# A change to a kernel

A Trainium2 kernel in raw Bass. Each change is traced through the code before it is run; then its result is given, and at the end why.

## The inputs

From the reference program:

~~~python
kernel_name = 'mk_flamingo_gated_d4_seqx_r4_60af94'
~~~

The reference program's inputs, by name, type and shape:

~~~text
x: float32 [8, 256, 256]
ctx_1024: float32 [8, 256, 256]
mask_Bx1xSxS2_bf0: bool [8, 1, 256, 256]
mask_Bx1xS2_ik1: int32 [8, 1, 256]
g_xattn: float32 [4]
g_ffn: float32 [4]
L0_xattn_Wq: float32 [256, 256]
L0_xattn_bq: float32 [256]
L0_xattn_Wk: float32 [256, 256]
L0_xattn_bk: float32 [256]
L0_xattn_Wv: float32 [256, 256]
L0_xattn_bv: float32 [256]
L0_xattn_Wo: float32 [256, 256]
L0_xattn_bo: float32 [256]
L0_ffn_Wg: float32 [256, 8]
L0_ffn_W1: float32 [8, 256, 1024]
L0_ffn_b1: float32 [8, 1024]
L0_ffn_W2: float32 [8, 1024, 256]
L0_ffn_b2: float32 [8, 256]
L0_ffn_Ws1: float32 [256, 1024]
L0_ffn_bs1: float32 [1024]
L0_ffn_Ws2: float32 [1024, 256]
L0_ffn_bs2: float32 [256]
L1_xattn_Wv: float32 [16, 16]
L1_xattn_Wk: float32 [16, 16]
L1_xattn_Wq: float32 [16, 16]
L1_xattn_Wo: float32 [256, 256]
L1_xattn_bo: float32 [256]
L1_ffn_W1: float32 [4, 256, 1024]
L1_ffn_b1: float32 [4, 1024]
L1_ffn_W2: float32 [4, 1024, 256]
L1_ffn_b2: float32 [4, 256]
L1_ffn_Wg: float32 [256, 4]
L1_ffn_bg: float32 [4]
L2_xattn_wq_w: float32 [256, 256]
L2_xattn_wq_b: float32 [256]
L2_xattn_wk_w: float32 [256, 256]
L2_xattn_wk_b: float32 [256]
L2_xattn_wv_w: float32 [256, 256]
L2_xattn_wv_b: float32 [256]
L2_xattn_wo_w: float32 [256, 256]
L2_xattn_wo_b: float32 [256]
L2_xattn_ln_g: float32 [256]
L2_xattn_ln_b: float32 [256]
L2_ffn_q_node_w: float32 [15, 256]
L2_ffn_q_node_b: float32 [15]
L2_ffn_q_w1: float32 [16, 256, 64]
L2_ffn_q_b1: float32 [16, 64]
L2_ffn_q_w2: float32 [16, 64, 256]
L2_ffn_q_b2: float32 [16, 256]
L2_ffn_k_node_w: float32 [15, 256]
L2_ffn_k_node_b: float32 [15]
L2_ffn_k_w1: float32 [16, 256, 64]
L2_ffn_k_b1: float32 [16, 64]
L2_ffn_k_w2: float32 [16, 64, 256]
L2_ffn_k_b2: float32 [16, 256]
L2_ffn_v_node_w: float32 [15, 256]
L2_ffn_v_node_b: float32 [15]
L2_ffn_v_w1: float32 [16, 256, 64]
L2_ffn_v_b1: float32 [16, 64]
L2_ffn_v_w2: float32 [16, 64, 256]
L2_ffn_v_b2: float32 [16, 256]
L3_xattn_Wq: float32 [256, 256]
L3_xattn_bq: float32 [256]
L3_xattn_Wk: float32 [256, 256]
L3_xattn_bk: float32 [256]
L3_xattn_Wv: float32 [256, 256]
L3_xattn_bv: float32 [256]
L3_xattn_Wo: float32 [256, 256]
L3_xattn_bo: float32 [256]
L3_xattn_g0: float32 [256]
L3_xattn_beta0: float32 [256]
L3_ffn_router_w: float32 [8, 256]
L3_ffn_router_b: float32 [8]
L3_ffn_w1: float32 [8, 256, 1024]
L3_ffn_b1: float32 [8, 1024]
L3_ffn_w2: float32 [8, 1024, 256]
L3_ffn_b2: float32 [8, 256]
L3_ffn_gamma: float32 [256]
L3_ffn_beta: float32 [256]
~~~

## The kernel

This version passes the check below. Parts that the changes do not touch are left out, as marked.

~~~python
from contextlib import ExitStack
import concourse.bass as bass
from concourse import mybir
P = 128
NBATCH, SEQ, D = 8, 256, 256
T = NBATCH * SEQ
NT = T // P
BLK = 512
NB = T // BLK
KD = D // P
H, HD = 16, 16
GH = P // HD
F = 1024
NF = F // P
E0, E1 = 9, 4
NLEAF, LEAFW, DEPTH, TREES = 16, 64, 4, 3
# ... lines 17 to 19 left out
BIG = 1.0e30
ALU = mybir.AluOpType
ACT = mybir.ActivationFunctionType
AXX = mybir.AxisListType.X
# ... lines 24 to 28 left out
ds = bass.ds
# ... lines 30 to 35 left out
NCOLS = sum(n for _, n in COLS.values())
# ... lines 37 to 44 stand in the diff
NPAIR = NLEAF // 2
# ... lines 46 to 52 stand in the diff
T_CHOSEN, T_PLACED, T_STEPS = 12, 35, 38
def wait(eng, sem, value):
    if not isinstance(value, int) or value > 0:
        eng.wait_ge(sem, value)
def decoder_kernel(nc, a, out):
    ctx = ExitStack()
    with ctx:
# ... lines 60 to 68 left out
        def psem(name):
            phase_sems.append(nc.alloc_semaphore(name=name))
            return phase_sems[-1]
# ... lines 72 to 76 left out
        xnT = sb("xnT", [P, KD, T])
        ctxT = sb("ctxT", [P, KD, T])
        wbuf = sb("wbuf", [P, 3, 4096])
        hbuf = sb("hbuf", [P, 4096])
        vbuf = sb("vbuf", [P, 4096])
# ... lines 82 to 90 left out
        xs = sb("xs", [P, 2, D])
        ts = sb("ts", [P, 2, D])
# ... lines 93 to 108 left out
        ident = sb("ident", [P, P])
# ... lines 110 to 114 left out
        rank = sb("rank", [P, E0 - 1])
        logit = sb("logit", [P, NT, E0 - 1])
        rt = sb("rt", [P, 3, NT, E0 - 1])
# ... lines 118 to 120 left out
        step_exp = sb("step_exp", [P, TREES * TSTEPS], I32)
# ... lines 122 to 129 left out
        ps = ctx.enter_context(nc.psum_tensor("ps", [P, 8, 512], F32))
# ... lines 131 to 134 left out
        w1 = [wbuf[:, s, 0:2048].rearrange("p (k f) -> p k f", k=KD) for s in range(3)]
        w2 = [wbuf[:, s, 2048:4096].rearrange("p (f d) -> p f d", f=NF) for s in range(3)]
# ... lines 137 to 172 left out
            def __init__(self, name, per, w=2):
                self.per, self.w = per, w
                self.link = psem(name + "_link")
                self.rstd = psem(name + "_rstd")
                self.centred = psem(name + "_centred")
# ... lines 178 to 229 left out
        def transpose_pair(pe, bank, src):
            for k in range(KD):
                for t in range(2):
                    ins = pe.transpose(ps[:, bank, k * SEQ + t * P:k * SEQ + (t + 1) * P], src[:, t, k * P:(k + 1) * P], ident[:, :])
            return ins
# ... lines 235 to 237 left out
        def phase_setup():
            cst = psem("cst")
# ... lines 240 to 247 left out
            with nc.Block() as block:
# ... lines 249 to 266 left out
                def _(pool):
# ... lines 268 to 279 left out
                    zeros = rt[:, 0, :, :].rearrange("p a b -> p (a b)")
# ... lines 281 to 312 left out
                def _(pe):
                    pe.wait_ge(cst, 4)
                    with pe.Fori(0, NB) as blk:
                        for u in range(2):
# ... lines 317 to 320 left out
                            wait(pe, kept[2 * u + 1], blk)
                            transpose_pair(pe, 2 * u + 1, prob[:, u].rearrange("p a b s -> p (a b) s")).then_inc(turned, 1)
        def phase_heads(l, sync_tail):
# ... lines 324 to 346 left out
            link = psem(n + "link")
# ... lines 348 to 351 left out
            va = [vbuf[:, i * 1024:(i + 1) * 1024].rearrange("p (t h c) -> p t h c", t=2, h=H) for i in range(2)]
            PT = wbuf[:, 1:3, :].rearrange("p a (b h s) -> p (a b) h s", h=2, s=SEQ)
# ... lines 354 to 361 stand in the diff
                b, rest = divmod(unit - AT[kind], UNITS)
                if rest or not 0 <= b < NBATCH or (kind in ("K0", "K1", "Q0", "Q1") and b % 2):
# ... lines 364 to 398 left out
            with nc.Block() as block:
# ... lines 400 to 403 left out
                def _(pool):
# ... lines 405 to 425 left out
                    def below_diagonal(b, k):
                        g, kt, p = st_tile(k)
# ... lines 428 to 782 left out
            h_full = psem(n + "h_full")
            h_in = psem(n + "h_in")
# ... lines 785 to 789 left out
            g_full = psem(n + "g_full")
            g_in = psem(n + "g_in")
# ... lines 792 to 799 left out
            link = psem(n + "link")
            tabled = psem(n + "tabled")
            expw = psem(n + "expw")
            cst = psem(n + "cst")
            sent = psem(n + "sent")
# ... lines 805 to 810 left out
            t_full = psem(n + "t_full")
# ... lines 812 to 824 left out
            second = nc.alloc_sbuf_tensor_at(f"{n}second", [P, n_exp, NF * D], F32, offset=places["wbuf"] + 2 * 4 * 4096)
# ... lines 826 to 829 left out
            def hidden(f):
                return ps[:, f % 4, 0:FINE]
# ... lines 832 to 834 left out
            def ring(eng, step):
                for s in range(2 * FIRST):
                    step(s, s % 2, s // 2, False)
                with eng.Fori(FIRST, pairs) as i:
                    for v in range(2):
                        step(i * 2 + v, v, i, False)
                step(steps - 1, 0, pairs, True)
# ... lines 842 to 856 left out
                    def step(ins):
                        count[0] += 1
                        ins.then_inc(link, 1)
                        dve.wait_ge(link, count[0])
# ... lines 861 to 981 left out
                    def ring_step(s, v, k, last):
                        dve.wait_ge(y_full[v], k + 1)
                        dve.wait_ge(y_st[v], k * 16)
                        dve.wait_ge(ld_b[v], k * 32 + 32)
                        dve.tensor_tensor(y_sb[v], ps[:, 4 + v, 0:D], b2_sb[:, v, :], ALU.add).then_inc(y_out[v], 1)
# ... lines 987 to 1117 left out
                    def rows_in(s):
                        act.wait_ge(g_full, s + 1)
                        act.activation(xgT, ps[:, 6, 0:KD * FINE].rearrange("p (k t) -> p k t", k=KD), ACT.Identity).then_inc(g_in, 1)
                    def ring_step(s, v, k, last):
                        act.wait_ge(ld_b[v], k * 32 + 32)
                        for f in range(NF):
                            act.wait_ge(h_full, (s + lead) * NF + (f + 1))
                            act.activation(hs[:, f, :], hidden(f), func, bias=b1_sb[:, v, f:f + 1]).then_inc(h_in, 1)
                        if not last:
                            rows_in(s + 1)
# ... lines 1128 to 1213 left out
                    def rows_T(v, k):
                        pe.wait_ge(ld_g[v], k * 16 + 16)
                        for kk in range(KD):
                            ins = pe.transpose(ps[:, 6, kk * FINE:(kk + 1) * FINE], xg_sb[v][:, kk * P:(kk + 1) * P], ident[:, :])
                        ins.then_inc(g_full, 1)
# ... lines 1219 to 1282 left out
            h_full = psem(n + "h_full")
            h_in = psem(n + "h_in")
# ... lines 1285 to 1287 left out
            g_full = psem(n + "g_full")
            g_in = psem(n + "g_in")
# ... lines 1290 to 1297 left out
            link = psem(n + "link")
            tabled = psem(n + "tabled")
            cst = psem(n + "cst")
            sent = psem(n + "sent")
# ... lines 1302 to 1306 left out
            t_full = psem(n + "t_full")
# ... lines 1308 to 1323 left out
            def hidden(f):
                return ps[:, f % 4, 0:FINE]
# ... lines 1326 to 1328 left out
            def ring(eng, step):
                for s in range(2 * FIRST):
                    step(s, s % 2, s // 2, False)
                with eng.Fori(FIRST, pairs) as i:
                    for v in range(2):
                        step(i * 2 + v, v, i, False)
                step(steps - 1, 0, pairs, True)
# ... lines 1336 to 1350 left out
                    def step(ins):
                        count[0] += 1
                        ins.then_inc(link, 1)
                        dve.wait_ge(link, count[0])
# ... lines 1355 to 1441 left out
                    def ring_step(s, v, k, last):
                        dve.wait_ge(y_full[v], k + 1)
                        dve.wait_ge(y_st[v], k * 16)
                        dve.wait_ge(ld_b[v], k * 32 + 32)
                        dve.tensor_tensor(y_sb[v], ps[:, 4 + v, 0:D], b2_sb[:, v, :], ALU.add).then_inc(y_out[v], 1)
# ... lines 1447 to 1547 left out
                    def rows_in(s):
                        act.wait_ge(g_full, s + 1)
                        act.activation(xgT, ps[:, 6, 0:KD * FINE].rearrange("p (k t) -> p k t", k=KD), ACT.Identity).then_inc(g_in, 1)
                    def ring_step(s, v, k, last):
                        act.wait_ge(ld_b[v], k * 32 + 32)
                        for f in range(NF):
                            act.wait_ge(h_full, s * NF + (f + 1))
                            act.activation(hs[:, f, :], hidden(f), func, bias=b1_sb[:, v, f:f + 1]).then_inc(h_in, 1)
                        if not last:
                            rows_in(s + 1)
# ... lines 1558 to 1618 left out
                    def rows_T(v, k):
                        pe.wait_ge(ld_g[v], k * 16 + 16)
                        for kk in range(KD):
                            ins = pe.transpose(ps[:, 6, kk * FINE:(kk + 1) * FINE], xg_sb[v][:, kk * P:(kk + 1) * P], ident[:, :])
                        ins.then_inc(g_full, 1)
# ... lines 1624 to 1795 left out
        class Single:
            def __init__(self, n):
                self.s_full = psem(n + "s_full")
                self.maxed = psem(n + "maxed")
                self.e_in = psem(n + "e_in")
                self.p_full = psem(n + "p_full")
                self.p_in = psem(n + "p_in")
# ... lines 1803 to 1817 left out
            def exps(self, act, blk, from_psum):
                for u in range(2):
                    for qt in range(2):
# ... lines 1821 to 1823 left out
                        act.activation(dst, src, ACT.Exp, bias=negmax[:, u, qt, 0:1], accum_out=rowsum[:, u, qt, 0:1]).then_inc(self.e_in, 1)
            def turned(self, act, blk):
                for u in range(2):
                    act.wait_ge(self.p_full, blk * 2 + (u + 1))
                    act.activation(probT[:, u].rearrange("p a b -> p (a b)"), ps[:, 6 + u, :], ACT.Identity).then_inc(self.p_in, 1)
# ... lines 1829 to 1836 stand in the diff
            counted = psem(n + "counted")
            cst = psem(n + "cst")
            r_full = psem(n + "r_full")
            r_in = psem(n + "r_in")
            ld_leafm = psem(n + "ld_leafm")
# ... lines 1842 to 1857 stand in the diff
            t_in = psem(n + "t_in")
            o_full = psem(n + "o_full")
            o_in = psem(n + "o_in")
            rg = psem(n + "rg")
# ... lines 1862 to 1868 stand in the diff
                return hbuf[:, o:o + w]
            decs, chA, chB = (hb(i * LT * NLEAF, LT * NLEAF).rearrange("p (t l) -> p t l", l=NLEAF) for i in range(3))
            o = 3 * LT * NLEAF
            chosen, s1, s2, tmp = (hb(o + i * LT * NPAIR, LT * NPAIR) for i in range(4))
            o += 4 * LT * NPAIR
            pq, pn, pa, pb = (hb(o + i * PT, PT) for i in range(4))
            flags = hb(o + 4 * PT, 2 * LT).rearrange("p (t f) -> p t f", f=2)
            upper, ones = oT[:, 0, 0:P], oT[:, 0, P:2 * P]
            stepno = dec[:, :, :, :].rearrange("p a b c -> p (a b c)")[:, 0:TSTEPS]
# ... lines 1878 to 1910 stand in the diff
                    count = [0]
                    def step(ins):
# ... lines 1913 to 1918 stand in the diff
                    nb = small[:, E1:].unsqueeze(1).broadcast_to([P, NT // 2, TREES * NODES])
# ... lines 1920 to 1932 left out
                    first, second = src[:, :, 0::2], src[:, :, 1::2]
                    by_tree = lambda x, e: x.rearrange("p (t e) -> p t e", e=e)
                    step(dve.tensor_tensor(by_tree(chosen, NPAIR), first, second, ALU.add))
                    assert count[0] == T_CHOSEN, count[0]
                    step(dve.tensor_reduce(flags[:, :, 0], first, AXX, ALU.add))
                    step(dve.tensor_reduce(flags[:, :, 1], second, AXX, ALU.add))
                    dve.wait_ge(r_in, NT // 2)
                    per_tok = flags.rearrange("p (t r) f -> p t (r f)", t=NT)
                    step(dve.tensor_copy(vbuf[:, 0:(NT - 1) * ROW].rearrange("p (t d) -> p t d", d=ROW)[:, :, D:ROW], per_tok[:, 0:NT - 1, :]))
                    step(dve.tensor_copy(x_row(NT - 1)[:, D:ROW], per_tok[:, NT - 1, :]))
                    dve.wait_ge(counted, 1)
                    by_tile = lambda x: x.rearrange("p (t e) -> p t e", e=PT)
                    before, total = ps[:, 6, 0:NT * PT], ps[:, 7, 0:NT * PT]
                    step(dve.tensor_copy(s1, total))
                    src, dst, sh = s1, s2, 1
                    while sh < NT:
                        dve.tensor_copy(by_tile(dst)[:, 0:sh, :], by_tile(src)[:, 0:sh, :])
                        step(dve.tensor_tensor(by_tile(dst)[:, sh:, :], by_tile(src)[:, sh:, :], by_tile(src)[:, 0:NT - sh, :], ALU.add))
                        src, dst, sh = dst, src, 2 * sh
# ... lines 1952 to 1960 stand in the diff
                        dve.tensor_copy(by_tree(dst, NPAIR)[:, :, 0:sh], by_tree(src, NPAIR)[:, :, 0:sh])
                        step(dve.tensor_tensor(by_tree(dst, NPAIR)[:, :, sh:], by_tree(src, NPAIR)[:, :, sh:], by_tree(src, NPAIR)[:, :, 0:NPAIR - sh], ALU.add))
# ... lines 1963 to 1966 left out
                    step(dve.tensor_tensor(tmp, chosen, place, ALU.mult))
# ... lines 1968 to 1996 stand in the diff
                            for qt in range(2):
                                dve.wait_ge(at.s_full, blk * 4 + (2 * u + qt + 1))
                                dve.tensor_reduce(negmax[:, u, qt, 0:1], ps[:, 2 * u + qt, 0:SEQ], AXX, ALU.max, negate=True).then_inc(at.maxed, 1)
# ... lines 2000 to 2014 left out
                        wait(dve, n_full, blk * 2)
# ... lines 2016 to 2071 stand in the diff
                    pool.wait_ge(link, T_PLACED)
                    pool.wait_ge(zeroed, 48)
                    for r in range(TREES):
                        for t in range(NT):
                            pool.indirect_dma_start(a[f"xt{r}"], bass.IndirectOffsetOnAxis(rowt[:, t * TREES + r:t * TREES + r + 1], 0),
                                                    x_row(t), None).then_inc(sent[r], 16)
# ... lines 2078 to 2117 stand in the diff
                                act.wait_ge(t_full, blk * 4 + (2 * i + u + 1))
                                act.activation(dst[:, :, u * SEQ:(u + 1) * SEQ], ps[:, 2 * i + u, :].rearrange("p (k t) -> p k t", k=KD),
                                               ACT.Identity, scale=(1.0 if i else D ** -0.5)).then_inc(t_in, 1)
# ... lines 2121 to 2126 left out
                def _(pe):
# ... lines 2128 to 2134 left out
                    for j in range(NT // 2):
                        wait(pe, r_in, max(0, j - 3))
# ... lines 2137 to 2141 left out
                    pe.wait_ge(link, T_CHOSEN)
# ... lines 2143 to 2187 stand in the diff
                        at.turn(pe, blk)
                        pe.wait_ge(got_v[blk], 64)
                        wait(pe, o_in, blk * 2)
                        for u in range(2):
                            pe.wait_ge(at.p_in, blk * 2 + (u + 1))
# ... lines 2193 to 2199 stand in the diff
                    norm_T(NB - 1)
# ... lines 2201 to 2470 left out
            h_full, h_in = psem(n + "h_full"), psem(n + "h_in")
            y_full, y_in = psem(n + "y_full"), psem(n + "y_in")
# ... lines 2473 to 2571 left out
        def during_attn0(sp):
            zero = rt[:, :, :, :].rearrange("p a b c -> p (a b c)")[:, 0:ROW]
            for r in range(TREES):
                sp.dma_start(a[f"xt{r}"].rearrange("(n p) d -> p n d", p=P),
                             zero.unsqueeze(1).broadcast_to([P, TSTEPS * SUB // P, ROW])).then_inc(zeroed, 16)
# ... lines 2577 to 2606 left out
def tree_records(v):
# ... lines 2608 to 2629 stand in the diff
    from concourse.bass_utils import run_bass_kernel_spmd
# ... lines 2631 to 2633 left out
    arrays = {
# ... lines 2635 to 2641 left out
        "rep": np.stack([np.tile(v[f"L1_xattn_{w}"].T, (GH, 1)) for w in ("Wq", "Wk", "Wv")], axis=1),
# ... lines 2643 to 2672 left out
    for r in range(TREES):
        a[f"xt{r}"] = nc.dram_tensor(f"tree{r}_rows", (TSTEPS * SUB, ROW), F32).ap()
        a[f"yt{r}"] = nc.dram_tensor(f"tree{r}_outputs", (TSTEPS * SUB, D), F32).ap()
    a["yg"] = nc.dram_tensor("expert_outputs", (XROWS, D), F32).ap()
# ... lines 2677 to 2679 left out
~~~

## The check

Each version is built for the chip and then run in the instruction-level simulator with its race detector on. The run must end, and the outputs must be finite and agree with the reference within bounds. A version can fail by a data race, a semaphore race, a deadlock, NaN or inf, wrong values, a read of memory that it has not written, or a refusal by the build. The simulator fills memory that was never written with NaN and refuses most reads of bytes that still belong to an earlier tile.

## Change 1, to the kernel above

~~~diff
--- before.py
+++ after.py
@@ -37,8 +37,7 @@
 NROWS = sum(n for _, n in ROWS.values())
 NSMALL = E1 + TREES * NODES
 NGATEW = (E0 - 1) + E1 + TREES * NODES
-SUB = 256
-STEPS_OF = tuple((n - e) // SUB + e for e, n in ((E0 - 1, 2 * T), (E1, T)))
+SUB = P
 FINE = P
 FINE_OF = tuple((n - e) // FINE + e for e, n in ((E0 - 1, 2 * T), (E1, T)))
 XROWS = 2 * T + max(FINE_OF) * FINE
@@ -46,7 +45,9 @@
 TSTEPS = (T - NPAIR) // SUB + NPAIR
 NFLAG = 2 * TREES
 ROW = D + NFLAG
-REC = 2 * D + 1
+NPART = 3 * NFLAG
+ROUND = 6
+REC = 2 * NPAIR * D
 EXP_LINK = 13
 CHOSEN_LINK = (14, 7)
 EXPERT_LINK = (30, 22)
@@ -354,8 +355,8 @@
             avs = [prob[:, i].rearrange("p a b s -> p (a b) s") for i in range(2)]
             ctx_tok = [probT[:, i] for i in range(2)]
             UNITS, LAG = 8, 10
-            AT = {"K0": -6, "K1": -5, "Q0": -4, "Q1": -3, "NMT": 9, "V": 12, "AV0": 16, "AV1": 20,
-                  "TOK0": 22, "TOK1": 23, "BACK": 25, "WO": 27, "LNT": 32}
+            AT = {"K0": -6, "K1": -6, "Q0": -4, "Q1": -4, "NMT": 8, "V": 12, "AV0": 16, "AV1": 20,
+                  "TOK0": 22, "TOK1": 22, "BACK": 24, "WO": 26, "LNT": 32}
             LAST = (NBATCH - 1) * UNITS + AT["LNT"]
             units = range(AT["K0"], LAST + 1)
             def due(kind, unit):
@@ -1829,8 +1830,6 @@
         vtok = rowsF[:, 4:8, :]
         def phase_trees(sync_tail):
             n = "L2f_"
-            SLOTS = 3
-            PER = TSTEPS // SLOTS
             TOTAL = TREES * TSTEPS
             nodes = psem(n + "nodes")
             link = psem(n + "link")
@@ -1842,16 +1841,18 @@
             blank = psem(n + "blank")
             leafm_in = psem(n + "leafm_in")
             sent = [psem(n + f"sent{r}") for r in range(TREES)]
-            ld_g = [psem(n + f"ld_g{v}") for v in range(SLOTS)]
-            ld_r = [psem(n + f"ld_r{v}") for v in range(SLOTS)]
+            ld_w2 = [psem(n + f"ld_tree{r}") for r in range(TREES)]
+            ld_b2 = psem(n + "ld_b2")
+            part = psem(n + "part")
+            placed = psem(n + "placed")
+            ld_g = [psem(n + f"ld_g{v}") for v in range(ROUND)]
             g_full = psem(n + "g_full")
-            g_in = psem(n + "g_in")
-            f_in = psem(n + "f_in")
+            x_in = psem(n + "x_in")
             h_full = psem(n + "h_full")
             h_in = psem(n + "h_in")
-            y_full = [psem(n + f"y_full{v}") for v in range(SLOTS)]
-            y_out = [psem(n + f"y_out{v}") for v in range(SLOTS)]
-            y_st = [psem(n + f"y_st{v}") for v in range(SLOTS)]
+            y_full = psem(n + "y_full")
+            y_out = psem(n + "y_out")
+            y_st = [psem(n + f"y_st{v}") for v in range(ROUND)]
             got = [psem(n + f"got{r}") for r in range(2)]
             got_v = [psem(n + f"got_v{blk}") for blk in range(NB)]
             t_full = psem(n + "t_full")
@@ -1862,7 +1863,7 @@
             n_full = psem(n + "n_full")
             xT_in = psem(n + "xT_in")
             nrm = Norm(n + "norm", 1, 4)
-            xs4 = hbuf[:, 0:1024].rearrange("p (t d) -> p t d", t=4)
+            xs4 = wbuf[:, 0, 0:1024].rearrange("p (t d) -> p t d", t=4)
             at = Single(n)
             LT, PT = TREES * NT, NPAIR * TREES
             def hb(o, w):
@@ -1878,33 +1879,58 @@
             stage_flat = stage[:, :, :].rearrange("p k t -> p (k t)")
             def x_row(i):
                 return vbuf[:, i * ROW:(i + 1) * ROW] if i < NT - 1 else stage_flat[:, 0:ROW]
-            leafm_room = stage_flat[:, ROW:ROW + TREES * P // 2]
-            leafm = leafm_room.bitcast(BF16).rearrange("p (r c) -> p r c", r=TREES)
-            leafm_ld = rt[0:NFLAG, :, :, :].rearrange("p a b c -> p (a b c)")
+            leafm_room = stage_flat[:, ROW:ROW + P // 2]
+            leafm = leafm_room.bitcast(BF16)
+            lead = rt[0:NPART, :, :, :].rearrange("p a b c -> p (a b c)")
+            leafm_ld, own = lead[:, 0:P], lead[:, P:P + TREES]
             prob_flat = prob[:, :, :, :, :].rearrange("p a b c s -> p (a b c s)")
             probT_flat = probT[:, :, :, :].rearrange("p a b s -> p (a b s)")
             att_flat = attw[:, 0].rearrange("p w k n -> p (w k n)")
             q_flat, k_flat = (x[:, :, :].rearrange("p k t -> p (k t)") for x in (qT, kT))
-            rows = [prob_flat[:, v * 2 * ROW:(v + 1) * 2 * ROW].rearrange("p (t d) -> p t d", t=2) for v in range(SLOTS)]
-            rec = [att_flat[:, v * REC:(v + 1) * REC] for v in range(SLOTS)]
-            b2r = [q_flat[:, v * D:(v + 1) * D] for v in range(SLOTS)]
-            hid = q_flat[:, SLOTS * D:SLOTS * D + SUB]
-            xT = k_flat[:, 0:KD * SUB].rearrange("p (k t) -> p k t", k=KD)
-            flagTb_room = k_flat[:, KD * SUB:KD * SUB + SLOTS * SUB // 2]
-            flagTb = [flagTb_room[:, v * SUB // 2:(v + 1) * SUB // 2].bitcast(BF16) for v in range(SLOTS)]
-            flagT = [ts[:, 0, :], ts[:, 1, :], xs[:, 0, :]]
-            y_sb = [probT_flat[:, v * 2 * D:(v + 1) * 2 * D].rearrange("p (t d) -> p t d", t=2) for v in range(SLOTS)]
-            outs = [x.rearrange("p (t d) -> p t d", t=NT) for x in (wbuf[:, 1, :], wbuf[:, 2, :], vbuf[:, :])]
-            def ring(eng, step):
+            rows = [prob_flat[:, v * ROW:(v + 1) * ROW] for v in range(ROUND)]
+            y_sb = [probT_flat[:, v * D:(v + 1) * D] for v in range(ROUND)]
+            hid = [q_flat[:, v * SUB:(v + 1) * SUB] for v in range(3)]
+            xT = [k_flat[:, v * D:(v + 1) * D] for v in range(3)]
+            flagT_room = k_flat[:, 3 * D:3 * D + 3 * SUB // 2]
+            flagT = [flagT_room[:, v * SUB // 2:(v + 1) * SUB // 2].bitcast(BF16) for v in range(3)]
+            b2_room = att_flat[:, 0:NPAIR * D // 2]
+            b2T = b2_room.bitcast(BF16)
+            w1s = [att_flat[:, NPAIR * D // 2 + v * D:NPAIR * D // 2 + (v + 1) * D] for v in range(3)]
+            b1c = att_flat[:, NPAIR * D // 2 + 3 * D:NPAIR * D // 2 + 3 * D + TREES * NPAIR].rearrange("p (r e) -> p r e", r=TREES)
+            w1r, w2r = ([wbuf[:, r % 2, i * NPAIR * D:(i + 1) * NPAIR * D].rearrange("p (e c) -> p e c", e=NPAIR) for r in range(TREES)] for i in range(2))
+            b2x = probT_flat[0:NFLAG, 0:NPAIR * D]
+            b2_mid, b2_low = (prob_flat[0:NFLAG, i * NPAIR * D // 2:(i + 1) * NPAIR * D // 2].bitcast(BF16) for i in range(2))
+            def out_tile(r, t):
+                if r == 1:
+                    b, j = t // 4, t % 4
+                    return xnT[:, j // 2, b * BLK + (j % 2) * D:b * BLK + (j % 2 + 1) * D]
+                return (hbuf if r == 0 else vbuf)[:, t * D:(t + 1) * D]
+            def turn_outputs(pe, bank, r, t0):
+                for k in range(KD):
+                    for t in range(2):
+                        ins = pe.transpose(ps[:, bank, k * SEQ + t * P:k * SEQ + (t + 1) * P], out_tile(r, t0 + t)[:, k * P:(k + 1) * P], ident[:, :])
+                return ins
+            class Step:
+                def __init__(self, r, i, j, ahead):
+                    n = r * TSTEPS + j + ahead
+                    self.g = n + i * ROUND
+                    if isinstance(i, int):
+                        r = self.g // TSTEPS
+                    self.r, self.s = r, self.g - r * TSTEPS
+                    self.v3, self.v, self.k = n % 3, n % ROUND, i + n // ROUND
+                def expert(self, eng):
+                    return eng.value_load(step_exp[0:1, ds(self.s + self.r * TSTEPS, 1)], min_val=0, max_val=NPAIR - 1)
+            def ring(eng, step, whole=TSTEPS // ROUND):
                 for r in range(TREES):
-                    whole = PER - (r == TREES - 1)
-                    with eng.Fori(0, whole) as i:
-                        for v in range(SLOTS):
-                            step(r, i * SLOTS + (r * TSTEPS + v), v, i + r * PER, False)
-                for v in range(SLOTS):
-                    step(TREES - 1, TOTAL - SLOTS + v, v, TREES * PER - 1, v == SLOTS - 1)
-            def after(v, k):
-                return (v + 1) % SLOTS, k + (v == SLOTS - 1)
+                    first = int(r == 0)
+                    if first:
+                        for j in range(ROUND):
+                            step(lambda ahead: Step(0, 0, j, ahead))
+                    with eng.Fori(first, whole) as i:
+                        for j in range(ROUND):
+                            step(lambda ahead: Step(r, i, j, ahead))
+                    for s in range(whole * ROUND, TSTEPS):
+                        step(lambda ahead: Step(r, s // ROUND, s % ROUND, ahead))
             with nc.Block() as block:
                 @block.vector
                 def _(dve):
@@ -1913,6 +1939,11 @@
                         count[0] += 1
                         ins.then_inc(link, 1)
                         dve.wait_ge(link, count[0])
+                    dve.wait_ge(ld_b2, 16)
+                    dve.wait_ge(part, 1)
+                    dve.tensor_tensor(b2x, b2x, b2T[0:NFLAG], ALU.subtract).then_inc(part, 1)
+                    dve.wait_ge(part, 3)
+                    dve.tensor_tensor(b2x, b2x, b2_mid, ALU.subtract).then_inc(part, 1)
                     dve.wait_ge(nodes, 1)
                     raw = chB.rearrange("p t l -> p (t l)")[:, 0:LT * NODES]
                     half = NT // 2 * TREES * NODES
@@ -1952,9 +1983,10 @@
                     step(dve.tensor_tensor(dst, src, total, ALU.subtract))
                     step(dve.tensor_tensor(dst, dst, before, ALU.add))
                     place = dst
-                    step(dve.tensor_scalar(pq, by_tile(src)[:, NT - 1, :], 1.0 / SUB, 1.0, ALU.mult, ALU.add))
-                    below = tmp[:, 0:PT * 8].rearrange("p (e j) -> p e j", j=8)
-                    step(dve.tensor_tensor(below, pq.unsqueeze(2).broadcast_to([P, PT, 8]), rank[:, :].unsqueeze(1).broadcast_to([P, PT, 8]), ALU.is_gt))
+                    step(dve.tensor_scalar(pq, by_tile(src)[:, NT - 1, :], 1.0 / SUB, None, ALU.mult))
+                    dve.wait_ge(cst, 3)
+                    below = tmp[:, 0:PT * NT].rearrange("p (e j) -> p e j", j=NT)
+                    step(dve.tensor_tensor(below, pq.unsqueeze(2).broadcast_to([P, PT, NT]), stepno[:, 0:NT].unsqueeze(1).broadcast_to([P, PT, NT]), ALU.is_gt))
                     step(dve.tensor_reduce(pn, below, AXX, ALU.add))
                     src, dst, other, sh = pn, pa, pb, 1
                     while sh < NPAIR:
@@ -1968,29 +2000,31 @@
                     step(dve.tensor_reduce(flags[:, :, 0], by_tree(tmp, NPAIR), AXX, ALU.add))
                     step(dve.tensor_copy(rowt[:, :], flags[:, :, 0]))
                     assert count[0] == T_PLACED, count[0]
-                    dve.wait_ge(cst, 3)
-                    full = tmp[:, 0:TOTAL * NPAIR].rearrange("p (r s e) -> p r s e", r=TREES, e=NPAIR)
-                    step(dve.tensor_tensor(full, by_tree(src, NPAIR).unsqueeze(2).broadcast_to([P, TREES, TSTEPS, NPAIR]),
+                    wide = hb(0, TOTAL * NPAIR)
+                    step(dve.tensor_tensor(wide.rearrange("p (r s e) -> p r s e", r=TREES, e=NPAIR),
+                                           by_tree(src, NPAIR).unsqueeze(2).broadcast_to([P, TREES, TSTEPS, NPAIR]),
                                            stepno.unsqueeze(1).unsqueeze(3).broadcast_to([P, TREES, TSTEPS, NPAIR]), ALU.is_le))
                     pair_of = s1[:, 0:TOTAL] if place is s2 else s2[:, 0:TOTAL]
-                    step(dve.tensor_reduce(pair_of, tmp[:, 0:TOTAL * NPAIR].rearrange("p (s e) -> p s e", e=NPAIR), AXX, ALU.add))
-                    for r in range(TREES):
-                        e = slice(r * TSTEPS, (r + 1) * TSTEPS)
-                        ins = dve.tensor_scalar(step_exp[:, e], pair_of[:, e], float(NPAIR - 1), float(r * NPAIR), ALU.min, ALU.add)
-                    step(ins)
+                    step(dve.tensor_reduce(pair_of, wide.rearrange("p (s e) -> p s e", e=NPAIR), AXX, ALU.add))
+                    step(dve.tensor_scalar(step_exp[:, :], pair_of, float(NPAIR - 1), None, ALU.min))
                     assert count[0] == T_STEPS, count[0]
                     dve.wait_ge(blank, 1)
-                    def flags_in(g, v):
-                        dve.wait_ge(g_full, g + 1)
-                        dve.tensor_copy(flagT[v][0:NFLAG], ps[0:NFLAG, 7, 0:SUB])
-                        dve.tensor_copy(flagTb[v][0:NFLAG], ps[0:NFLAG, 7, 0:SUB]).then_inc(f_in, 1)
-                    def ring_step(r, g, v, k, last):
-                        if not last:
-                            flags_in(g + 1, after(v, k)[0])
-                        dve.wait_ge(y_full[v], k + 1)
-                        dve.wait_ge(y_st[v], k * 16)
-                        dve.tensor_copy(y_sb[v], ps[:, 3 + v, :].rearrange("p (t d) -> p t d", t=2)).then_inc(y_out[v], 1)
-                    flags_in(0, 0)
+                    dve.wait_ge(ld_leafm, 16)
+                    def rows_in(s):
+                        if not isinstance(s.s, int) or s.s <= 2:
+                            dve.wait_ge(ld_w2[s.r], 16)
+                        e = s.expert(dve)
+                        wait(dve, y_full, s.g - 2)
+                        dve.tensor_copy(w1s[s.v3], w1r[s.r][:, ds(e, 1), :][:, 0, :])
+                        dve.wait_ge(g_full, s.g + 1)
+                        dve.tensor_copy(xT[s.v3], ps[:, s.v3, 0:D])
+                        dve.tensor_scalar(flagT[s.v3][0:NPART], ps[0:NPART, s.v3, D:D + SUB], own[:, s.r:s.r + 1], None, ALU.mult).then_inc(x_in, 1)
+                    def ring_step(at_step):
+                        s = at_step(2)
+                        if s.r < TREES:
+                            rows_in(s)
+                    rows_in(Step(0, 0, 0, 0))
+                    rows_in(Step(0, 0, 1, 0))
                     ring(dve, ring_step)
                     for blk in range(NB):
                         for u in range(2):
@@ -2016,56 +2050,45 @@
                         nrm.result(dve, blk, 0, lambda t: xs4[:, t, :], xp)
                 @block.sync
                 def _(sp):
-                    sp.dma_start(leafm_ld, a["leafm"]).then_inc(ld_leafm, 16)
+                    sp.dma_start(lead[:, 0:P + TREES], a["leafm"]).then_inc(ld_leafm, 16)
+                    sp.dma_start(b2x, a["L2_b2r"]).then_inc(ld_b2, 16)
+                    def load_tree(r):
+                        sp.dma_start(wbuf[:, r % 2, :], a["L2_rec"][r, :, 0:REC]).then_inc(ld_w2[r], 16)
+                    load_tree(0)
+                    load_tree(1)
+                    sp.dma_start(b1c, a["L2_rec"][:, :, REC:REC + NPAIR].rearrange("r p e -> p r e")).then_inc(ld_b2, 16)
                     sync_tail(sp)
-                    def load_weights(r, s, v, k):
-                        e = sp.value_load(step_exp[0:1, ds(s + r * TSTEPS, 1)], min_val=0, max_val=TREES * NPAIR - 1)
-                        wait(sp, y_full[v], k)
-                        sp.dma_start(rec[v], a["L2_rec"][ds(e, 1)].rearrange("e p c -> (e p) c")).then_inc(ld_r[v], 16)
-                        sp.dma_start(b2r[v][0:NFLAG], a["L2_b2r"][ds(e, 1)].rearrange("e p d -> (e p) d")).then_inc(ld_r[v], 16)
-                    def load_rows_of(r, s, v):
-                        wait(sp, g_full, s + (r * TSTEPS - SLOTS + 1))
-                        sp.dma_start(rows[v], a[f"xt{r}"][ds(s * SUB, SUB)].rearrange("(t p) d -> p t d", p=P)).then_inc(ld_g[v], 16)
-                    def store(r, s, v, k):
-                        sp.wait_ge(y_out[v], k + 1)
-                        sp.dma_start(a[f"yt{r}"][ds(s * SUB, SUB)].rearrange("(t p) d -> p t d", p=P), y_sb[v]).then_inc(y_st[v], 16)
-                    def rest(r, s, v, k):
-                        if isinstance(s, int) and s < SLOTS:
-                            store(r - 1, s + TSTEPS - SLOTS, v, k - 1)
-                        else:
-                            store(r, s - SLOTS, v, k - 1)
-                        load_weights(r, s, v, k)
-                        if isinstance(s, int) and s == TSTEPS - 1:
-                            if r < TREES - 1:
-                                sp.wait_ge(sent[r + 1], NT * 16)
-                                load_rows_of(r + 1, 0, 0)
-                        else:
-                            load_rows_of(r, s + 1, (v + 1) % SLOTS)
                     sp.wait_ge(blank, 1)
-                    sp.wait_ge(link, T_STEPS)
-                    for v in range(SLOTS):
-                        load_weights(0, v, v, 0)
+                    sp.wait_ge(part, 5)
+                    for i, src in enumerate((b2_mid, b2_low)):
+                        sp.dma_start(b2T[(i + 1) * NFLAG:(i + 2) * NFLAG], src).then_inc(placed, 16)
+                    sp.wait_ge(placed, 32)
+                    def load_rows_of(s):
+                        wait(sp, g_full, s.g - (ROUND - 1))
+                        sp.dma_start(rows[s.v], a[f"xt{s.r}"][ds(s.s * SUB, SUB)]).then_inc(ld_g[s.v], 16)
+                    def store(s):
+                        sp.wait_ge(y_out, s.g + 1)
+                        sp.dma_start(a[f"yt{s.r}"][ds(s.s * SUB, SUB)], y_sb[s.v]).then_inc(y_st[s.v], 16)
+                    def ring_step(at_step):
+                        done, coming = at_step(0), at_step(8)
+                        store(done)
+                        if isinstance(done.s, int) and done.r == 0 and done.s == TSTEPS - 1:
+                            load_tree(2)
+                        if coming.r < TREES:
+                            if isinstance(coming.s, int) and coming.s == 0:
+                                sp.wait_ge(sent[coming.r], NT * 16)
+                            load_rows_of(coming)
                     sp.wait_ge(sent[0], NT * 16)
-                    for s in range(SLOTS + 1):
-                        load_rows_of(0, s, s % SLOTS)
-                    for r in range(TREES):
-                        if r:
-                            for v in range(SLOTS):
-                                rest(r, v, v, r * PER)
-                        with sp.Fori(1, PER - 1) as i:
-                            for v in range(SLOTS):
-                                rest(r, i * SLOTS + v, v, i + r * PER)
-                        for v in range(SLOTS):
-                            rest(r, TSTEPS - SLOTS + v, v, r * PER + PER - 1)
-                    for v in range(SLOTS):
-                        store(TREES - 1, TSTEPS - SLOTS + v, v, TREES * PER - 1)
+                    for s in range(8):
+                        load_rows_of(Step(0, 0, s, 0))
+                    ring(sp, ring_step, TSTEPS // ROUND - 1)
                 @block.gpsimd
                 def _(pool):
                     pool.memset(ones, 1.0).then_inc(cst, 1)
                     pool.wait_ge(cst, 1)
                     pool.affine_select(out=upper, in_=ones, pattern=[[1, P]], compare_op=ALU.is_gt, fill=0.0,
                                        base=0, channel_multiplier=-1).then_inc(cst, 1)
-                    for room in (q_flat[:, 0:SLOTS * D], flagTb_room, leafm_room, ts[:, :, :], xs[:, 0, :]):
+                    for room in (flagT_room, leafm_room, b2_room):
                         ins = pool.memset(room, 0.0)
                     ins.then_inc(blank, 1)
                     pool.iota(stepno, pattern=[[1, TSTEPS]], base=0, channel_multiplier=0, allow_small_or_imprecise_dtypes=True).then_inc(cst, 1)
@@ -2078,40 +2101,54 @@
                     for r in range(TREES):
                         pool.wait_ge(sent[r], NT * 16)
                     for r in range(TREES):
-                        for v in range(SLOTS):
-                            pool.wait_ge(y_st[v], PER * (r + 1) * 16)
+                        for v in range(ROUND):
+                            pool.wait_ge(y_st[v], len(range(v, TSTEPS * (r + 1), ROUND)) * 16)
                         for t in range(NT):
-                            pool.indirect_dma_start(outs[r][:, t, :], None, a[f"yt{r}"],
+                            pool.indirect_dma_start(out_tile(r, t), None, a[f"yt{r}"],
                                                     bass.IndirectOffsetOnAxis(rowt[:, t * TREES + r:t * TREES + r + 1], 0)).then_inc(got[r] if r < 2 else got_v[t // 4], 16)
                     for blk in range(NB):
                         nrm.power(pool, blk, 0)
                 @block.scalar
                 def _(act):
+                    act.wait_ge(blank, 1)
+                    act.wait_ge(ld_b2, 16)
+                    act.activation(b2T[0:NFLAG], b2x, ACT.Identity).then_inc(part, 1)
+                    act.wait_ge(part, 2)
+                    act.activation(b2_mid, b2x, ACT.Identity).then_inc(part, 1)
+                    act.wait_ge(part, 4)
+                    act.activation(b2_low, b2x, ACT.Identity).then_inc(part, 1)
                     for j in range(NT // 2):
                         act.wait_ge(r_full, j + 1)
                         for t in range(2):
                             ins = act.activation(x_row(2 * j + t)[:, 0:D], ps[:, j % 4, t * D:(t + 1) * D], ACT.Identity)
                         ins.then_inc(r_in, 1)
                     act.wait_ge(ld_leafm, 16)
-                    act.wait_ge(blank, 1)
-                    act.activation(leafm[0:NFLAG].rearrange("p r c -> p (r c)"), leafm_ld, ACT.Identity).then_inc(leafm_in, 1)
-                    def rows_in(g):
-                        act.wait_ge(g_full, g + 1)
-                        act.activation(xT, ps[:, 6, :].rearrange("p (k t) -> p k t", k=KD), ACT.Identity).then_inc(g_in, 1)
-                    def ring_step(r, g, v, k, last):
-                        act.wait_ge(ld_r[v], k * 32 + 32)
-                        act.wait_ge(h_full, g + 1)
-                        act.activation(hid, ps[:, v, 0:SUB], ACT.Relu, bias=rec[v][:, REC - 1:REC]).then_inc(h_in, 1)
-                        if not last:
-                            rows_in(g + 1)
+                    act.activation(leafm[0:NPART], leafm_ld, ACT.Identity).then_inc(leafm_in, 1)
+                    act.wait_ge(ld_b2, 32)
+                    act.wait_ge(link, T_STEPS)
+                    def hidden(s):
+                        e = s.expert(act)
+                        wait(act, y_full, s.g - 2)
+                        act.wait_ge(h_full, s.g + 1)
+                        act.activation(hid[s.v3], ps[:, 3 + s.v3, 0:SUB], ACT.Relu, bias=b1c[:, s.r, ds(e, 1)]).then_inc(h_in, 1)
+                    def outputs(s):
+                        act.wait_ge(y_full, s.g + 1)
+                        if not isinstance(s.k, int) or s.k:
+                            act.wait_ge(y_st[s.v], s.k * 16)
+                        act.activation(y_sb[s.v], ps[:, 3 + s.v3, SUB:SUB + D], ACT.Identity).then_inc(y_out, 1)
+                    def ring_step(at_step):
+                        s = at_step(1)
+                        if s.r < TREES:
+                            hidden(s)
+                        outputs(at_step(0))
                     def norm_T(blk):
                         for u in range(2):
                             act.wait_ge(n_full, blk * 2 + (u + 1))
                             store_T(act, xnT, 6 + u, blk, u).then_inc(xT_in, 1)
-                    rows_in(0)
+                    hidden(Step(0, 0, 0, 0))
                     ring(act, ring_step)
-                    for v in range(SLOTS):
-                        act.wait_ge(y_st[v], TREES * PER * 16)
+                    for v in range(ROUND):
+                        act.wait_ge(y_st[v], len(range(v, TOTAL, ROUND)) * 16)
                     for blk in range(NB):
                         for i, dst in enumerate((qT, kT)):
                             for u in range(2):
@@ -2143,45 +2180,53 @@
                     pe.wait_ge(cst, 2)
                     pe.matmul(ps[:, 6, 0:LT * NPAIR], upper, chosen, start=True, stop=True)
                     pe.matmul(ps[:, 7, 0:LT * NPAIR], ones, chosen, start=True, stop=True).then_inc(counted, 1)
-                    def rows_T(v, k):
-                        pe.wait_ge(ld_g[v], k * 16 + 16)
-                        transpose_pair(pe, 6, rows[v])
-                        for t in range(2):
-                            ins = pe.transpose(ps[0:NFLAG, 7, t * P:(t + 1) * P], rows[v][:, t, D:ROW], ident[:, :])
-                        ins.then_inc(g_full, 1)
-                    def ring_step(r, g, v, k, last):
-                        pe.wait_ge(g_in, g + 1)
-                        pe.wait_ge(f_in, g + 1)
-                        pe.wait_ge(ld_r[v], k * 32 + 32)
-                        w1r, w2r = rec[v][:, 0:D], rec[v][:, D:2 * D]
-                        for kk in range(KD):
-                            pe.matmul(ps[:, v, 0:SUB], w1r[:, kk * P:(kk + 1) * P], xT[:, kk, :], start=(kk == 0), stop=False)
-                        pe.matmul(ps[:, v, 0:SUB], leafm[:, r, :], flagTb[v], start=False, stop=True).then_inc(h_full, 1)
-                        if not last:
-                            rows_T(*after(v, k))
-                        wait(pe, y_out[v], k)
-                        pe.wait_ge(h_in, g + 1)
-                        for t in range(2):
-                            o = ps[:, 3 + v, t * D:(t + 1) * D]
-                            pe.matmul(o, hid[:, t * P:(t + 1) * P], w2r, start=True, stop=False)
-                            ins = pe.matmul(o, flagT[v][:, t * P:(t + 1) * P], b2r[v], start=False, stop=True)
-                        ins.then_inc(y_full[v], 1)
+                    def rows_T(s):
+                        pe.wait_ge(ld_g[s.v], s.k * 16 + 16)
+                        for k in range(KD):
+                            pe.transpose(ps[:, s.v3, k * P:(k + 1) * P], rows[s.v][:, k * P:(k + 1) * P], ident[:, :])
+                        flags_thrice = rows[s.v][:, D:ROW].unsqueeze(1).broadcast_to([P, 3, NFLAG])
+                        pe.matmul(ps[0:NPART, s.v3, D:D + SUB], flags_thrice, ident[:, :], start=True, stop=True).then_inc(g_full, 1)
+                    def first_product(s):
+                        pe.wait_ge(x_in, s.g + 1)
+                        wait(pe, y_out, s.g - 2)
+                        h = ps[:, 3 + s.v3, 0:SUB]
+                        for k in range(KD):
+                            pe.matmul(h, w1s[s.v3][:, k * P:(k + 1) * P], xT[s.v3][:, k * P:(k + 1) * P], start=(k == 0), stop=False)
+                        pe.matmul(h, leafm, flagT[s.v3], start=False, stop=True).then_inc(h_full, 1)
+                    def second_product(s):
+                        e = s.expert(pe)
+                        pe.wait_ge(h_in, s.g + 1)
+                        y = ps[:, 3 + s.v3, SUB:SUB + D]
+                        pe.matmul(y, hid[s.v3], w2r[s.r][:, ds(e, 1), :][:, 0, :], start=True, stop=False)
+                        pe.matmul(y, flagT[s.v3], b2T.rearrange("p (e d) -> p e d", e=NPAIR)[:, ds(e, 1), :][:, 0, :], start=False, stop=True).then_inc(y_full, 1)
+                    def ring_step(at_step):
+                        coming, near = at_step(2), at_step(1)
+                        if coming.r < TREES:
+                            rows_T(coming)
+                        if near.r < TREES:
+                            first_product(near)
+                        second_product(at_step(0))
                     def norm_T(blk):
                         pe.wait_ge(nrm.link, nrm.done(blk, 0))
                         wait(pe, xT_in, blk * 2)
                         for u in range(2):
                             transpose_pair(pe, 6 + u, xs4[:, 2 * u:2 * u + 2, :]).then_inc(n_full, 1)
                     pe.wait_ge(leafm_in, 1)
-                    rows_T(0, 0)
+                    pe.wait_ge(placed, 32)
+                    for r in range(2):
+                        pe.wait_ge(ld_w2[r], 16)
+                    pe.wait_ge(link, T_STEPS)
+                    rows_T(Step(0, 0, 0, 0))
+                    rows_T(Step(0, 0, 1, 0))
+                    first_product(Step(0, 0, 0, 0))
                     ring(pe, ring_step)
-                    for v in range(SLOTS):
-                        pe.wait_ge(y_out[v], TREES * PER)
+                    pe.wait_ge(y_out, TOTAL)
                     for blk in range(NB):
                         wait(pe, at.e_in, blk * 4)
                         for i in range(2):
                             pe.wait_ge(got[i], NT * 16)
                             for u in range(2):
-                                transpose_pair(pe, 2 * i + u, outs[i][:, blk * 4 + 2 * u:blk * 4 + 2 * u + 2, :]).then_inc(t_full, 1)
+                                turn_outputs(pe, 2 * i + u, i, blk * 4 + 2 * u).then_inc(t_full, 1)
                         pe.wait_ge(t_in, blk * 4 + 4)
                         at.scores(pe, blk)
                         wait(pe, xT_in, max(0, blk - 1) * 2)
@@ -2193,7 +2238,7 @@
                             for t in range(2):
                                 for kt in range(2):
                                     ins = pe.matmul(ps[:, 4 + u, t * D:(t + 1) * D], probT[:, u, kt, t * P:(t + 1) * P],
-                                                    outs[2][:, blk * 4 + 2 * u + kt, :], start=(kt == 0), stop=(kt == 1))
+                                                    out_tile(2, blk * 4 + 2 * u + kt), start=(kt == 0), stop=(kt == 1))
                             ins.then_inc(o_full, 1)
                         if blk:
                             norm_T(blk - 1)
@@ -2608,22 +2653,22 @@
     import numpy as np
     out = []
     for t in "qkv":
-        w1 = v[f"L2_ffn_{t}_w1"].reshape(NPAIR, 2, KD, P, LEAFW).transpose(0, 3, 2, 1, 4).reshape(NPAIR, P, D)
-        out.append(np.concatenate([w1, v[f"L2_ffn_{t}_w2"].reshape(NPAIR, P, D), v[f"L2_ffn_{t}_b1"].reshape(NPAIR, P, 1)], axis=2))
-    return np.concatenate(out)
+        w1 = v[f"L2_ffn_{t}_w1"].reshape(NPAIR, 2, KD, P, LEAFW).transpose(3, 0, 2, 1, 4).reshape(P, NPAIR * D)
+        w2 = v[f"L2_ffn_{t}_w2"].reshape(NPAIR, P, D).transpose(1, 0, 2).reshape(P, NPAIR * D)
+        out.append(np.concatenate([w1, w2, v[f"L2_ffn_{t}_b1"].reshape(NPAIR, P).T], axis=1))
+    return np.stack(out)
 def tree_biases(v):
     import numpy as np
-    out = np.zeros((TREES, NPAIR, NFLAG, D), np.float32)
-    for r, t in enumerate("qkv"):
-        out[r, :, 2 * r:2 * r + 2] = v[f"L2_ffn_{t}_b2"].reshape(NPAIR, 2, D)
-    return out.reshape(TREES * NPAIR, NFLAG, D)
+    return np.concatenate([v[f"L2_ffn_{t}_b2"].reshape(NPAIR, 2, D).transpose(1, 0, 2).reshape(2, NPAIR * D) for t in "qkv"])
 def leaf_masks():
     import numpy as np
-    out = np.zeros((NFLAG, TREES, 2, LEAFW), np.float32)
+    out = np.zeros((NPART, P + TREES), np.float32)
     for r in range(TREES):
         for leaf in range(2):
-            out[2 * r + leaf, r, 1 - leaf] = -BIG
-    return out.reshape(NFLAG, TREES * P)
+            out[2 * r + leaf, (1 - leaf) * LEAFW:(2 - leaf) * LEAFW] = -BIG
+            for part in range(3):
+                out[part * NFLAG + 2 * r + leaf, P + r] = 1.0
+    return out
 def kernel(**inputs):
     import numpy as np
     import concourse.bacc as bacc
~~~

### Trace

**Step 1. Hunks in order.**
- Constants: `SUB` 256 → 128, so `TSTEPS` = 2040 // 128 + 8 = 23 and `TOTAL` = 69. `NPART` = 18, `ROUND` = 6, `REC` = 4096, `ROW` = 262.
- `AT` in the heads phase: unit offsets move.
- Tree semaphores: per-tree `ld_w2`, one `ld_b2`, `part`, `placed`, six `ld_g` and `y_st`, single `y_full` and `y_out`.
- `xs4` moves to `wbuf[:, 0]`; leaf masks become 18 rows.
- Views: `rows` in prob, `y_sb` in probT, `hid` in qT, `xT` and `flagT` in kT, `b2T`, `w1s`, `b1c` in attw, weights in `wbuf` slots 0 and 1, outputs in hbuf, xnT, vbuf. `Step` is new and `ring` is rewritten.
- Vector: bias split, new placement arithmetic, `rows_in`.
- Sync: loads, stores, bias placement.
- Pool: memset rooms, `y_st` counts, gather targets.
- Scalar: bias split, `hidden`, `outputs`.
- Tensor: `rows_T`, `first_product`, `second_product`, `out_tile` reads.
- Host: records, biases, masks.

**Step 2. Heads schedule.** K0 and K1 now share unit -6, Q0 and Q1 share -4, and TOK0 and TOK1 share 22. The bodies that consume these units are left out, so nothing printed shows a clash. This stays open.

**Step 3. Placement arithmetic.** `below` takes 24 * 16 = 384 columns, and `tmp` has 48 * 8 = 384, so it fits. Comparing count / 128 > j for j = 0..15 gives the ceiling, at most 16. `stepno` is covered by `dve.wait_ge(cst, 3)`. `wide` takes 552 columns over `decs`, whose last use precedes `chosen`. After 35 steps come three more (compare, reduce, scalar), so `T_STEPS` = 38 holds.

**Step 4. Step indices.** `whole` = 3, so the loops cover s = 0..17 (in tree 0 only 6..17, since its s = 0..5 are static trips) and static trips cover 18..22. In a loop, lookahead 2 reaches 19, inside one tree. On sync, `whole` = 2, and 11 + 8 = 19 is also inside. For s = 22, r = 1, ahead 2: n = 23 + 4 + 2 = 29, g = 29 + 18 = 47, r = 2, s = 1, v3 = 2, v = 5, k = 3 + 4 = 7 = 47 // 6. This is consistent. At r = 2, s = 22, ahead 1, g = 69 gives r = 3, and the `r < TREES` guards skip it.

**Step 5. Row banks 0–2.** `rows_T(g+3)` has no wait of its own on the bank that vector reads. It runs in ring step g+1, after `first_product(g+1)` in ring step g waited `x_in` ≥ g+2. Vector has therefore left step g's bank. Earlier scalar reads of these banks end before `leafm_in`.

**Step 6. Banks 3–5.** Hidden uses columns 0:128 and the output 128:384 of one bank. The output's `start=True` clears the bank's bits only after `h_in`, when the hidden group is complete. `first_product(g+3)` waits `y_out` ≥ g+1, so scalar has read the output. No two groups are open at once.

**Step 7. Row and output slots.** Sync's load of g+8 overwrites rows of g+2 and waits `g_full` ≥ g+3. Ring step g on the tensor engine raises that before it needs g+8, so no cycle forms. The first eight loads need `g_full` 1 and 2, which the two prologue calls give. `y_sb` slot reuse waits `y_st[v]` ≥ 16k, and the next store on that semaphore follows it, so increments never mix there.

**Step 8. Weight reuse.** `load_tree(2)` writes slot 0 after `y_out` ≥ 23, so tree 0's reads are over. Vector waits `ld_w2[2]` at s = 0, 1, 2, and `x_in` carries the order to the tensor engine. Slot 0 then becomes `xs4` after `y_out` 69 and the gathers.

**Step 9. Output tiles.** Tree 1 tiles fill xnT: 16 tiles of 256 columns over 4096. `norm_T(blk)` overwrites only block blk, whose tiles the tensor engine has already turned. hbuf and vbuf are dead by the time `y_st` and `sent` are met.

**Step 10. Bias split chain.** `part` goes scalar 1, vector 2, scalar 3, vector 4, scalar 5; each producer waits on the preceding count, so the chain is ordered. `placed` takes two transfers and every waiter asks for the full 32.

**Step 11. `ld_b2`.** Sync issues
`sp.dma_start(b2x, a["L2_b2r"]).then_inc(ld_b2, 16)`, then `load_tree(0)`, `load_tree(1)`, then
`sp.dma_start(b1c, ...).then_inc(ld_b2, 16)`.
Is anything between the first and the last that waits for `b2x`? `load_tree` contains only a `dma_start`, and the line before is another `dma_start`; there is no wait. Two transfers on one semaphore are therefore in flight together, total 32.

Who waits for less than 32? Vector has `dve.wait_ge(ld_b2, 16)` before it reads and rewrites `b2x`; scalar has `act.wait_ge(ld_b2, 16)` before it reads `b2x`. Both mean "b2x has landed". The Trainium skill's DMA page says a transfer's 16 comes as separate increments from engines that finish independently, and that when two transfers share one semaphore a wait for the first can pass on the second's early completions.

The shares need not be complete pieces: `b2x` has six partitions, so by that page's rule for the engine count it may run on six engines, with the sequencer posting the other 10 at once. `b1c` has outermost size 3, so 13 of its 16 could be posted at issue. Ten plus thirteen is already 23, above 16, with no bias data landed.

**Step 12. Could order on sync's queue close it?** The same page says completion is not FIFO per issuing engine. The two weight loads between them go to other semaphores and delay nothing at issue. Scalar's `act.wait_ge(blank, 1)` orders Pool's memsets, not the `b2x` transfer. Vector's `part` ≥ 1 comes from scalar, which relied on the same unsafe wait. The later `act.wait_ge(ld_b2, 32)` is sound, but comes too late for `b2x`. The wait at 16 can be met by different increments, and it stays open.

**Step 13. Remaining places.** `own[:, s.r:s.r + 1]` is an [18, 1] fp32 scalar read after `ld_leafm`. `flagT` and `b2T` rows from 18 up are zeroed before `blank`. `flags_thrice` repeats six columns three times in the stationary operand, giving 18 output rows that match `NPART`. The sizes of prob, probT and attw are in left-out lines.

**Step 14. Weighing.** The ring, banks, slots and counts close. The certain defect is `ld_b2`: two unordered 16-increments with waits at 16, met at the head of the tree phase. Stale or unwritten bias reads would be its consequence, but the ambiguous wait itself is present on every schedule and is met first. The heads offsets remain unseen. The forecast is a semaphore race on `ld_b2`.

Verdict before the run: it fails with a semaphore race (chance of passing: 25 in 100).

### Result

The version was refused by the build.

~~~text
AssertionError: matmul: the stationary operand (lhsT) lowers to [[2048, 128], [0, 3], [1, 6]], which must be a [K, M] pattern with exactly one free dimension (got 3 dims including the partition dim); slice or rearrange lhsT so its free dims merge (the compiler back end: "RHS AP can only have one free dimension")
  line 2647, in decoder_kernel: phase_trees(during_ffn2)
  line 2163, in phase_trees: @block.tensor
  line 2219, in _: rows_T(Step(0, 0, 0, 0))
  line 2188, in rows_T: pe.matmul(ps[0:NPART, s.v3, D:D + SUB], flags_thrice, ident[:, :], start=True, stop=True).then_inc(g_full, 1)
~~~

## Trying a fix

The message rejects the stationary operand of the last matmul in `rows_T`. The change's `flags_thrice` inserts a zero-step dimension, so `rows[s.v][:, D:ROW]` lowers to `[[2048, 128], [0, 3], [1, 6]]`: 128 partitions, three repeats, six flags. A step of 0 and a step of 1 cannot merge into one free dimension. A repair can supply 18 adjacent columns. Widening the rows in DRAM would also widen `x_row`, and 15 rows of 274 exceed the 4096 columns of `vbuf`. Repeating a DMA's source is allowed, so a second load can append two flag copies in SBUF only. Separately, step 11's fault is present: the `b1c` transfer shares `ld_b2` with `b2x`, and both waits at 16 could count either. Issuing `b1c` only after the first 16 orders its increments behind those counted ones.

~~~diff
--- before.py
+++ after.py
@@ -1888,5 +1888,5 @@
             att_flat = attw[:, 0].rearrange("p w k n -> p (w k n)")
             q_flat, k_flat = (x[:, :, :].rearrange("p k t -> p (k t)") for x in (qT, kT))
-            rows = [prob_flat[:, v * ROW:(v + 1) * ROW] for v in range(ROUND)]
+            rows = [prob_flat[:, v * (D + NPART):(v + 1) * (D + NPART)] for v in range(ROUND)]
             y_sb = [probT_flat[:, v * D:(v + 1) * D] for v in range(ROUND)]
             hid = [q_flat[:, v * SUB:(v + 1) * SUB] for v in range(3)]
@@ -2057,4 +2057,5 @@
                     load_tree(0)
                     load_tree(1)
+                    sp.wait_ge(ld_b2, 16)
                     sp.dma_start(b1c, a["L2_rec"][:, :, REC:REC + NPAIR].rearrange("r p e -> p r e")).then_inc(ld_b2, 16)
                     sync_tail(sp)
@@ -2066,5 +2067,7 @@
                     def load_rows_of(s):
                         wait(sp, g_full, s.g - (ROUND - 1))
-                        sp.dma_start(rows[s.v], a[f"xt{s.r}"][ds(s.s * SUB, SUB)]).then_inc(ld_g[s.v], 16)
+                        sp.dma_start(rows[s.v][:, 0:ROW], a[f"xt{s.r}"][ds(s.s * SUB, SUB)]).then_inc(ld_g[s.v], 16)
+                        sp.dma_start(rows[s.v][:, ROW:D + NPART].rearrange("p (c f) -> p c f", c=2),
+                                     a[f"xt{s.r}"][ds(s.s * SUB, SUB), D:ROW].unsqueeze(1).broadcast_to([P, 2, NFLAG])).then_inc(ld_g[s.v], 16)
                     def store(s):
                         sp.wait_ge(y_out, s.g + 1)
@@ -2182,8 +2185,8 @@
                     pe.matmul(ps[:, 7, 0:LT * NPAIR], ones, chosen, start=True, stop=True).then_inc(counted, 1)
                     def rows_T(s):
-                        pe.wait_ge(ld_g[s.v], s.k * 16 + 16)
+                        pe.wait_ge(ld_g[s.v], s.k * 32 + 32)
                         for k in range(KD):
                             pe.transpose(ps[:, s.v3, k * P:(k + 1) * P], rows[s.v][:, k * P:(k + 1) * P], ident[:, :])
-                        flags_thrice = rows[s.v][:, D:ROW].unsqueeze(1).broadcast_to([P, 3, NFLAG])
+                        flags_thrice = rows[s.v][:, D:D + NPART]
                         pe.matmul(ps[0:NPART, s.v3, D:D + SUB], flags_thrice, ident[:, :], start=True, stop=True).then_inc(g_full, 1)
                     def first_product(s):
~~~

The stationary operand becomes 18 unit-step columns. Six slots of 274 take 1644 columns, inside the 2048-column row of `prob` shown in the message. Both loads of a slot precede `k * 32 + 32`, and the next pair waits on `g_full`, so counts do not mix. The extra wait on `ld_b2` depends only on an already issued transfer. Risks are the broadcast DRAM source, the unseen heads bodies and faults that the build refusal hid. Chance of passing: 66 in 100.

The patched version passed the check.

The run confirms that 18 adjacent columns build and that the ring's counts of `k * 32 + 32` and its results hold; the patched version was not run on a chip. The patch cures the refusal and keeps the change, at one more load per step. The wait before `b1c` gives up its overlap with `b2x` and also delays `sync_tail(sp)`; no run tested that hunk alone, so its need is not proven by the check.

## Why change 1 failed

The deciding rule is in the message: lhsT must be a [K, M] pattern with exactly one free dimension. Before the change the flags reached the tensor engine as `rows[v][:, t, D:ROW]`, six adjacent columns, and nothing repeated them inside an operand.

The wait on `ld_b2` concerns a second weakness, which the refused build never reached. Before the change the waits on the shared `ld_r[v]` asked for the full 32.

On a chip. The build refuses this version, so no program exists and nothing reaches a chip.

The trace in hindsight. Step 13 went wrong. It says `flags_thrice` "repeats six columns three times in the stationary operand, giving 18 output rows that match `NPART`". It checked the count of rows but never wrote out the operand's access pattern; the old code passed slices such as `w1r[:, kk * P:(kk + 1) * P]` there.

Steps 11 and 12 describe a real weakness of the code: two transfers in flight add to `ld_b2` while waits stand at 16. The patched version no longer has it, since `b1c` is issued only after the first 16 has arrived. Step 11's arithmetic is false, however: `b1c` and its source, rearranged to `p r e`, have the 128 partitions outermost, not the size 3, so by the page's rule that transfer runs on 16 engines and the sequencer posts nothing for it at issue. The 10 posted for `b2x` plus six early completions of `b1c` would still reach 16, so the weakness stands. Whether the race detector would report it was not run. Step 14's ranking was false in any case, as a build refusal comes before any simulated race.

To carry over. When a change passes a new broadcast or rearranged view as a matmul's stationary operand, write its [step, count] list and confirm that everything after the partition dim merges into one free dimension; the right number of columns is not enough.
